# A change to a kernel

A Trainium2 kernel in raw Bass. Each change is traced through the code before it is run; then its result is given, and at the end why.

## The inputs

From the reference program:

~~~python
kernel_name = 'mk_decoder_preln_d1_seqx_r8_c416c8'
~~~

The reference program's inputs, by name, type and shape:

~~~text
x: float32 [64, 64, 128]
ctx_1024: float32 [64, 64, 128]
mask_BxSxS2_if1: int32 [64, 64, 64]
L0_attn_wq: float32 [128, 128]
L0_attn_bq: float32 [128]
L0_attn_wk: float32 [128, 128]
L0_attn_bk: float32 [128]
L0_attn_wv: float32 [128, 128]
L0_attn_bv: float32 [128]
L0_attn_wo: float32 [128, 128]
L0_attn_bo: float32 [128]
L0_xattn_qw: float32 [128, 128]
L0_xattn_qb: float32 [128]
L0_xattn_kw: float32 [128, 128]
L0_xattn_kb: float32 [128]
L0_xattn_vw: float32 [128, 128]
L0_xattn_vb: float32 [128]
L0_xattn_ow: float32 [128, 128]
L0_xattn_ob: float32 [128]
L0_ffn_centroids: float32 [8, 128]
L0_ffn_ln_g: float32 [8, 128]
L0_ffn_ln_b: float32 [8, 128]
L0_ffn_w1: float32 [8, 512, 128]
L0_ffn_b1: float32 [8, 512]
L0_ffn_w2: float32 [8, 128, 512]
L0_ffn_b2: float32 [8, 128]
~~~

## The kernel

This version passes the check below. Parts that the changes do not touch are left out, as marked.

~~~python
import concourse.bass as bass
from concourse import mybir
from contextlib import ExitStack
B, S, D, H = 64, 64, 128, 16
HD = D // H
E, F = 8, 512
P = 128
T = B * S
NT = T // P
CHUNK = 512
UNITS = CHUNK // P
SEQS = CHUNK // S
NCH = T // CHUNK
# ... lines 14 to 18 left out
FT = 40
FU = 10
RING = 5
# ... lines 22 to 27 stand in the diff
C_ID, C_TRI, C_COS, C_SIN = 0, 128, 256, 320
# ... lines 29 to 35 stand in the diff
                  w1t, w2t, b1c, b2, out):
    f32, f16, bf16, i32 = mybir.dt.float32, mybir.dt.float16, mybir.dt.bfloat16, mybir.dt.int32
    ALU, ACT, AX = mybir.AluOpType, mybir.ActivationFunctionType, mybir.AxisListType
    es = ExitStack()
    with es:
        def sb(name, shape, dt=f32):
# ... lines 42 to 49 stand in the diff
        negid = sb("negid", [P, P], bf16)
        idb = sb("idb", [P, P], bf16)
        dupid = [sb(f"dupid{b}", [P, 2, S], bf16) for b in range(2)]
        sel16 = sb("sel16", [P, 2, 2, GROUPS, STK], f16)
        ones = sb("ones", [P, P])
        minus_half = sb("minus_half", [P, UNITS])
        eps_col = sb("eps_col", [P, UNITS])
# ... lines 57 to 65 left out
        wpack = sb("wpack", [P, E, WCOLS])
# ... lines 67 to 83 left out
        spare_pool = sb("spare_pool", [P, FU])
# ... lines 85 to 95 left out
        on = sb("on", [P, H, HD])
# ... lines 97 to 99 left out
        def late_sb(i, *dims):
            size = 1
            for d in dims:
                size *= d
# ... lines 104 to 112 stand in the diff
        r2 = sb("r2", [P, UNITS])
# ... lines 114 to 138 stand in the diff
        hT = [late_sb(i, FC, P) for i in range(2)]
        yt = [late_sb(2, D + 1) for i in range(RING)]
        bank = [es.enter_context(nc.psum_tensor(f"bank{i}", [P, 512], f32)) for i in range(8)]
        bankA, bankB, bankO, bankY, bankP = bank[0:2], bank[2:4], bank[4], bank[5], bank[6:8]
        w_in, x_in, c_in = sem("w_in"), [sem("x_in0"), sem("x_in1")], [sem("c_in0"), sem("c_in1")]
        m_in, madd_ok = [sem("m_in0"), sem("m_in1")], sem("madd_ok")
        ffw_in, w1_in = sem("ffw_in"), sem("w1_in")
        sel_zero = sem("sel_zero")
        setup_dve, setup_pool = sem("setup_dve"), sem("setup_pool")
        v9_zero, v9_ok = sem("v9_zero"), sem("v9_ok")
        bo_mm, bo_done = sem("bo_mm"), sem("bo_done")
        spare, ln_own, ln_stats, rstd_own, rstd_ok = sem("spare"), sem("ln_own"), sem("ln_stats"), sem("rstd_own"), sem("rstd_ok")
        xn_ok, xb_ok = sem("xn_ok"), sem("xb_ok")
        p_mm, p_read = sem("p_mm"), [sem("p_read0"), sem("p_read1")]
        rope_ok, hi_ok, lo_ok = sem("rope_ok"), sem("hi_ok"), sem("lo_ok")
        kbd_ok = sem("kbd_ok")
        a_mm, mx_ok, b_mm, exp_ok, pv_mm = sem("a_mm"), sem("mx_ok"), sem("b_mm"), sem("exp_ok"), sem("pv_mm")
        rden_ok, on_ok, ot_mm, ot_ok, wo_mm, res_ok = (sem("rden_ok"), sem("on_ok"), sem("ot_mm"), sem("ot_ok"),
                                                       sem("wo_mm"), sem("res_ok"))
        b1_mm, b1_ok = sem("b1_mm"), sem("b1_ok")
# ... lines 159 to 174 stand in the diff
        START = 1
# ... lines 176 to 182 stand in the diff
        CROSS_ITEMS = [n for step in STEPS_CROSS for part in step for n in part]
        def items(k):
            return SELF_ITEMS if k % PH < 2 else CROSS_ITEMS
        def step_items(k, u, when):
            return (STEPS_SELF if k % PH < 2 else STEPS_CROSS)[u][when]
# ... lines 188 to 194 stand in the diff
        def place(k, item):
            return sum(len(items(j)) for j in range(k)) + items(k).index(item)
        def pbank(k, item):
            return place(k, item) % 2
        def written(it, k, item):
            return it * BODY_USES + (place(k, item) + 1)
        def earlier_read(it, k, item):
            return it * (BODY_USES // 2) + place(k, item) // 2
        def read_out(it, k, item):
            return it * (BODY_USES // 2) + (place(k, item) // 2 + 1)
        block = es.enter_context(nc.Block())
        @block.sync
        def _(sp):
# ... lines 208 to 233 left out
            for e in range(E):
                sp.dma_start(wpack[:, e, F:2 * F].rearrange("p (c d) -> p c d", c=FC),
                             w2t[e, :, :].rearrange("(c p) d -> p c d", p=P)).then_inc(ffw_in, 16)
                sp.dma_start(wpack[:, e, 2 * F + FC:WCOLS], b2[e:e + 1, :].to_broadcast([P, D])).then_inc(ffw_in, 16)
            with sp.Fori(0, ITERS - 1) as it:
                for k in range(2):
                    row = ((it + 1) * 2 + k) * CHUNK
                    sp.wait_ge(xn_ok, it * PH + (k + 3))
                    load_x(row, k)
                    sp.wait_ge(p_mm, written(it, k + 2, "C"))
                    load_ctx(row, k + 2)
                    sp.wait_ge(madd_ok, it * 2 + (k + 1))
# ... lines 246 to 256 stand in the diff
                sp.dma_start(wb[r][:, :], wflat[:, bass.ds(col, WCOLS)]).then_inc(wb_in[r], 16)
            def next_tiles(i, last):
                for j in range(FU):
                    sp.wait_ge(y_ok, i * FU + (j + 1 + Y0))
# ... lines 261 to 264 left out
            with sp.Fori(0, FT // FU - 1) as i:
                next_tiles(i, False)
            next_tiles(FT // FU - 1, True)
# ... lines 268 to 274 stand in the diff
                sp.dma_start(out[c * CHUNK:(c + 1) * CHUNK, :].rearrange("(u p) d -> p u d", p=P),
                             x2[:, 4 * c:4 * c + 4, :]).then_inc(out_done, 16)
            sp.wait_ge(out_done, 16 * (NT // 4))
# ... lines 278 to 286 stand in the diff
                        pe.wait_ge(p_mm, written(it, k, name) - 1)
                        pe.sem_inc(p_mm, 1)
                    return
                par, bk = k % 2, bankP[pbank(k, name)]
                if place(k, name) > 1 or k > 0:
                    pe.wait_ge(p_read[pbank(k, name)], earlier_read(it, k, name))
# ... lines 293 to 302 left out
                elif name[0] == "S":
                    part, g = "KQ".index(name[1]), int(name[2])
# ... lines 305 to 318 left out
                    last = nc.tensor.matmul(bk[:, :].rearrange("p (b s) -> p b s", b=SEQS), w[:, wi, :], (xnT if name[0] == "Q" else src)[:, :, 0, :], start=True, stop=True)
                last.then_inc(p_mm, 1)
            UB = PH * UNITS
            def bank_for(it, k, name):
                kk, nm = finish_place(it, k, name)
                pe.wait_ge(p_read[pbank(kk, nm)], earlier_read(it, kk, nm))
                return bankP[pbank(kk, nm)]
            def transpose_rows(it, k):
                bk = bank_for(it, k, "L")
                pe.wait_ge(xl_ok, finished(it, k))
                for u in range(UNITS):
                    last = nc.tensor.transpose(bk[:, u * P:(u + 1) * P], xl[:, u, :], ident)
                last.then_inc(p_mm, 1)
            def affinity(it, k):
                bk = bank_for(it, k, "A")
                kl, nl = finish_place(it, k, "L")
                pe.wait_ge(p_read[pbank(kl, nl)], read_out(it, kl, nl))
# ... lines 336 to 341 stand in the diff
                    pe.wait_ge(madd_ok, it * 2 + (k - 1))
                if u < 2:
                    pe.wait_ge(kbd_ok, it * (PH * 2) + (2 * k + u + 1))
                if u == 0:
                    for name in ("SQ2", "SQ3"):
                        pe.wait_ge(p_read[pbank(k, name)], read_out(it, k, name))
# ... lines 348 to 362 left out
            def scores_t(it, k, u, b):
                par = k % 2
# ... lines 365 to 426 left out
            def phase(it, k, last=False):
                for u in range(UNITS):
# ... lines 429 to 438 left out
                        item(it, k + 1, name)
                    if ahead or u < UNITS - 1:
# ... lines 441 to 449 stand in the diff
                        item(it, k + 1, name)
            phase(0, 0)
            with pe.Fori(0, ITERS - 1) as it:
                for k in range(1, PH + 1):
                    phase(it, k)
            for k in range(1, PH):
                phase(ITERS - 1, k, k == PH - 1)
            out_transpose(ITERS - 1, PH - 1, UNITS - 1)
# ... lines 458 to 467 stand in the diff
            def up_t(i, j):
                pe.wait_ge(xt_in[j % RING], i * (FU // RING * 16) + (j // RING + 1) * 16)
                pe.wait_ge(xtT_ok, i * FU + (j - 1 + XT0))
                nc.tensor.transpose(bankA[j % 2][:, 0:P], xt[j % RING][:, 0:D], ident).then_inc(xtT_mm, 1)
# ... lines 472 to 504 left out
        def _(act):
# ... lines 506 to 527 left out
            def values(it, k, name):
# ... lines 529 to 533 left out
                for t in range(2):
                    half = slice(t * S, (t + 1) * S)
                    ins = nc.scalar.activation(v9[k % 2][half, 4 * j:4 * j + 4, :, t, 0:HD], src[half, :, :, t, :], ACT.Copy)
                ins.then_inc(p_read[pbank(k, name)], 1)
            def stack(it, k, name):
                bk, g = bankP[pbank(k, name)], int(name[2])
# ... lines 540 to 542 left out
            def copy_rows_t(it, k):
                kk, nm = finish_place(it, k, "L")
# ... lines 545 to 551 left out
            def prepare(it, k, names):
                for name in names:
# ... lines 554 to 563 left out
                    elif name in ("V0", "V1"):
                        values(it, k, name)
            act.wait_ge(bo_mm, 1)
            nc.scalar.activation(bo_eff[:, :, :].rearrange("p a d -> p (a d)"), bankY[:, 0:2 * P], ACT.Copy).then_inc(bo_done, 1)
# ... lines 568 to 577 stand in the diff
                    ahead = not last
                    exps(it, k, u, 0)
                    if ahead and u == 2:
                        prepare(it, k + 1, ["K"])
# ... lines 582 to 593 left out
            with act.Fori(0, ITERS - 1) as it:
                for k in range(1, PH + 1):
                    phase(it, k)
            for k in range(1, PH):
# ... lines 598 to 604 stand in the diff
                if j > 0:
                    act.wait_ge(h_mm, i * FU + (j - 1 + START))
                nc.scalar.activation(xtT[j % 2][:, :], bankA[j % 2][:, 0:P], ACT.Copy).then_inc(xtT_ok, 1)
            def hidden_act(i, j):
                act.wait_ge(h_mm, i * FU + (j + 1 + START))
                act.wait_ge(y_mm, i * FU + (j - 1 + Y0))
                for c in range(2):
                    ins = nc.scalar.activation(hT[j % 2][:, c, :], bankB[j % 2][:, c * P:(c + 1) * P], ACT.Relu,
# ... lines 613 to 624 left out
        def _(dve):
            UB = PH * UNITS
            for s in (on_ok, res_ok):
                dve.sem_inc(s, START)
# ... lines 629 to 631 left out
            for i in range(2):
                for t in range(2):
                    ins = nc.vector.memset(v9[i][t * S:(t + 1) * S, :, :, t, HD], 1.0)
            ins.then_inc(v9_ok, 1)
# ... lines 636 to 641 stand in the diff
                for t in range(2):
                    nc.vector.tensor_copy(dupid[b][:, t, :], cst[:, C_ID + b * S:C_ID + (b + 1) * S]).then_inc(setup_dve, 1)
            dve.wait_ge(sel_zero, 1)
            for part, blocks in enumerate((((0, 2), (1,)), ((0, 1), (2,)))):
                for hl in range(2):
                    for blk in blocks[hl]:
                        ins = nc.vector.tensor_copy(sel16[:, part, hl, :, 32 * blk:32 * blk + 32],
                                                    ident.rearrange("p (g r) -> p g r", g=GROUPS))
            ins.then_inc(setup_dve, 1)
            def rows(k, u):
                return (xin if k % PH < 2 else x1)[k % 2][:, u, :]
            def row_stats(it, k, u):
# ... lines 654 to 658 left out
                ins = nc.vector.bn_stats(stats[:, u, :], rows(k, u))
                if u == UNITS - 1:
                    ins.then_inc(ln_own, 1)
            def moments(it, k):
                dve.wait_ge(ln_own, it * PH + (k + 1))
                nc.vector.memset(scratch[:, 0:1], 0.0).then_inc(spare, 1)
                for u in range(UNITS):
                    ins = nc.vector.bn_aggr(mv[:, u, :], stats[:, u, :])
                ins.then_inc(ln_stats, 1)
            def norm(it, k):
# ... lines 669 to 671 left out
                for u in range(UNITS):
                    ins = nc.vector.tensor_scalar(xn[:, u, :], rows(k, u), mv[:, u, 0:1], rstd[:, u:u + 1], ALU.subtract, ALU.mult)
# ... lines 674 to 721 left out
                nc.vector.tensor_copy((ks if name[1] == "K" else qs[k % 2])[:, g, :], bk[0:STK, :])\
# ... lines 723 to 744 left out
            def out_stats(it, k, u):
                dve.wait_ge(res_ok, it * UB + (k * UNITS + u + 1 + START))
                nc.vector.memset(scratch[:, 1:2], 0.0).then_inc(spare, 1)
                ins = nc.vector.bn_stats(stat3[:, u, :], x2[:, bass.ds(it * (2 * UNITS) + ((k % 2) * UNITS + u), 1), :]
# ... lines 749 to 751 left out
            def out_moments(it, k):
                dve.wait_ge(mv3_own, finished(it, k))
                nc.vector.memset(scratch[:, 2:3], 0.0).then_inc(spare, 1)
                for u in range(UNITS):
                    ins = nc.vector.bn_aggr(mv3[:, u, :], stat3[:, u, :])
                ins.then_inc(mv3_ok, 1)
            def third_norm(it, k):
                dve.wait_ge(b1_mm, 1)
                dve.wait_ge(scaled, 1)
                dve.wait_ge(xhat_ok, finished(it, k) - 1 + START)
                dve.wait_ge(base_ok, finished(it, k) - 1 + START)
                dve.wait_ge(r_ok, finished(it, k))
                for u in range(UNITS):
                    ins = nc.vector.tensor_scalar(xl[:, u, :], x2[:, bass.ds(it * (2 * UNITS) + ((k - 3) * UNITS + u), 1), :]
# ... lines 766 to 777 stand in the diff
                else:
                    out_stats(it, pk, pu)
            def phase(it, k, last=False, more=True):
                for u in range(UNITS):
                    ahead = not last
                    pk, pu = (k, u - 1) if u else (k - 1, UNITS - 1)
                    if k or u:
                        copy_out_t(it, pk, pu)
                        residual(it, pk, pu)
                    if ahead and u == 2 and (k + 1) % PH < 2:
                        rotate(it, k + 1, "Q")
                        rotate(it, k + 1, "Qr")
                    if ahead and u == UNITS - 1:
# ... lines 791 to 796 stand in the diff
                        moments(it, k + 1)
                    normalise(it, k, u)
                    if k > 2 and u == 0:
# ... lines 800 to 807 stand in the diff
                        if u == 1 and (k + 1) % PH < 2:
                            rotate(it, k + 1, "K")
                            rotate(it, k + 1, "Kr")
                        if u == 1 and (k + 1) % PH > 1:
                            mask_terms(it, k + 1)
                        if u == 2 and (k + 2) % PH < 2 and more:
                            for v in range(UNITS):
# ... lines 815 to 820 stand in the diff
            with dve.Fori(0, ITERS - 1) as it:
                for k in range(1, PH + 1):
                    phase(it, k)
            for k in range(1, PH):
                phase(ITERS - 1, k, k == PH - 1, False)
            copy_out_t(ITERS - 1, PH - 1, UNITS - 1)
            residual(ITERS - 1, PH - 1, UNITS - 1)
# ... lines 828 to 872 stand in the diff
            dve.wait_ge(sig_ok, 1)
            chained(nc.vector.tensor_scalar(amax[:, :], alpha[:, :], 1.0, None, ALU.add))
            chained(nc.vector.reciprocal(alpha[:, :], amax[:, :]))
            dve.sem_inc(relu_dve, Y0)
            dve.sem_inc(y_ok, Y0)
            def hidden(i, j):
                dve.wait_ge(h_mm, i * FU + (j + 1 + START))
                dve.wait_ge(y_mm, i * FU + (j - 1 + Y0))
                for c in range(2, FC):
                    ins = nc.vector.tensor_scalar(hT[j % 2][:, c, :], bankP[j % 2][:, (c - 2) * P:(c - 1) * P],
# ... lines 883 to 898 left out
            with dve.Fori(1, FT // FU - 1) as i:
                tiles(i, False, False)
            tiles(FT // FU - 1, False, True)
# ... lines 902 to 908 stand in the diff
            UB = PH * UNITS
            pool.sem_inc(base_ok, START)
            nc.gpsimd.memset(minus_half[:, :], -0.5)
            nc.gpsimd.memset(eps_col[:, :], EPS)
# ... lines 913 to 929 stand in the diff
                pool.wait_ge(ln_stats, it * PH + (k + 1))
                if k > 0:
                    pool.wait_ge(xn_ok, it * PH + k)
                nc.gpsimd.tensor_tensor(ve[:, :], mv[:, :, 1], eps_col[:, :], ALU.add).then_inc(rstd_own, 1)
# ... lines 934 to 960 left out
            def deviations(it, k):
                count = [(k - 3) * 5]
                def chained(ins):
                    count[0] += 1
                    ins.then_inc(r_own, 1)
                    pool.wait_ge(r_own, it * 10 + count[0])
                pool.wait_ge(mv3_ok, finished(it, k))
# ... lines 968 to 970 left out
                chained(nc.gpsimd.tensor_tensor(rtmp[:, :], rtmp[:, :], mv3[:, :, 1], ALU.mult))
                chained(nc.gpsimd.tensor_tensor(rtmp[:, :], rtmp[:, :], eps_col[:, :], ALU.add))
                pool.wait_ge(xhat_ok, finished(it, k) - 1 + START)
                nc.gpsimd.tensor_tensor(r2[:, :], rtmp[:, :], minus_half[:, :], ALU.pow).then_inc(r_ok, 1)
            def add_rows(it, k):
# ... lines 976 to 981 stand in the diff
                if k > 2:
                    deviations(it, k)
                if not last:
                    low(it, k + 1, 0)
# ... lines 986 to 994 stand in the diff
            for k in range(1, PH):
# ... lines 996 to 1007 stand in the diff
                    nc.gpsimd.tensor_tensor(spare_pool[:, j:j + 1], eps_col[:, 0:1], eps_col[:, 0:1], ALU.add).then_inc(yt_taken, 1)
                    pool.indirect_dma_start(ys_dram, bass.IndirectOffsetOnAxis(ap=yt[j % RING][:, D:D + 1].bitcast(i32), axis=0),
                                            yt[j % RING][:, 0:D], None).then_inc(yt_out[j % RING], 16)
def kernel(**inputs):
    import numpy as np
# ... lines 1013 to 1019 left out
    bq, bk = a["L0_attn_bq"], a["L0_attn_bk"]
    bias_cols = np.stack([bq, bq[rot], bk, bk[rot], a["L0_xattn_qb"], a["L0_xattn_kb"]], axis=1)
    consts = np.zeros((P, C_END), np.float32)
# ... lines 1023 to 1025 left out
    freqs = np.arange(S, dtype=np.float32)[:, None] * inv_freq[None, :]
    emb = np.concatenate([freqs, freqs], axis=-1)
    sign = np.where(np.arange(HD) < HD // 2, -1.0, 1.0)
    consts[:, C_COS:C_COS + S] = np.tile(np.cos(emb).T, (H, 1))
    consts[:, C_SIN:C_SIN + S] = np.tile((np.sin(emb) * sign).T, (H, 1))
# ... lines 1031 to 1042 stand in the diff
        "bo_rows": np.stack([a["L0_attn_bo"], a["L0_xattn_ob"]])[None],
        "consts": consts, "centro": a["L0_ffn_centroids"].T, "ln_g": a["L0_ffn_ln_g"].T, "ln_b": a["L0_ffn_ln_b"].T,
        "w1t": a["L0_ffn_w1"].transpose(0, 2, 1), "w2t": a["L0_ffn_w2"].transpose(0, 2, 1),
        "b1c": a["L0_ffn_b1"].reshape(E, FC, P).transpose(2, 0, 1), "b2": a["L0_ffn_b2"],
# ... lines 1047 to 1056 left out
~~~

## The check

Each version is built for the chip and then run in the instruction-level simulator with its race detector on. The run must end, and the outputs must be finite and agree with the reference within bounds. A version can fail by a data race, a semaphore race, a deadlock, NaN or inf, wrong values, a read of memory that it has not written, or a refusal by the build. The simulator fills memory that was never written with NaN and refuses most reads of bytes that still belong to an earlier tile. The race detector takes semaphore waits and drains, with what follows from them, as order. Queue order serves between TensorE's matmuls and transposes, except in the row-tile case below; on another engine it does not order a compute instruction's write after an earlier compute instruction's read, whatever the distance. It also counts as data races, when nothing orders them, two engines on one PSUM bank and 32-partition quadrant, reads included; two matmuls from different row tiles of one tiling mode into one bank and quadrant; and two Pool instructions in which different Q7 cores both read or both write the same 16 partitions, the cores being counted from each operand's start partition. A wait on an engine's compute instruction covers its earlier compute instructions. Most reads of SBUF or PSUM bytes last written under another tensor's name are refused, padding included.

## Change 1, to the kernel above

~~~diff
--- before.py
+++ after.py
@@ -22,6 +22,9 @@
 EPS = 1e-5
 MASKED = -2.0 ** 40
 SCALE = HD ** -0.5
+CAP = T + P
+SPARE = FT - NT
+PADS = (E + SPARE) * P
 WCOLS = F + F + FC + D
 PH = 4
 ITERS = NCH // 2
@@ -29,7 +32,8 @@
 C_MASK = 384
 C_RANK = 388
 C_SEG = 396
-C_IOTA = C_SEG + E * NT
+C_REGION = C_SEG + E * UNITS
+C_IOTA = C_REGION + E
 C_END = C_IOTA + FT
 (WQ, WQR, WK, WKR, WV, WO, XQ, XK, XV, XO) = range(10)
 def decoder_layer(nc, x, tok_ids, pad_ids, ctx_in, mask_q, mask_k, wts, bias_cols, bv_cols, bo_rows, consts, centro, ln_g, ln_b,
@@ -42,8 +46,8 @@
             return es.enter_context(nc.sbuf_tensor(name, shape, dt))
         def sem(name):
             return es.enter_context(nc.semaphore(name))
-        xs_dram = nc.dram_tensor("sorted_in", (FT * P, D + 1), f32, kind="Internal").ap()
-        ys_dram = nc.dram_tensor("results", (T + FT * P, D), f32, kind="Internal").ap()
+        xs_dram = nc.dram_tensor("sorted_in", (E * CAP + SPARE * P, D + 1), f32, kind="Internal").ap()
+        ys_dram = nc.dram_tensor("results", (T + PADS, D), f32, kind="Internal").ap()
         cst = sb("cst", [P, C_END])
         ident = cst[:, C_ID:C_ID + P]
         tri = cst[:, C_TRI:C_TRI + P]
@@ -104,9 +108,10 @@
             got, late[i] = late[i][:, 0:size], late[i][:, size:]
             return got if len(dims) == 1 else got.rearrange("p (a b) -> p a b", a=dims[0])
         x2 = sb("x2", [P, NT, D])
-        pads = sb("pads", [P, FT])
+        pads = sb("pads", [P, E + SPARE])
         toks = sb("toks", [P, NT])
-        xhat = sb("xhat", [P, NT, D + 1])
+        xhat = [sb(f"xhat{i}", [P, UNITS, D + 1]) for i in range(2)]
+        ybuf = wpack[:, :, :].rearrange("p e c -> p (e c)")[:, 0:NT * D].rearrange("p (t d) -> p t d", d=D)
         stat3 = sb("stat3", [P, UNITS, 6])
         mv3 = sb("mv3", [P, UNITS, 2])
         r1 = sb("r1", [P, UNITS])
@@ -114,25 +119,34 @@
         rtmp = sb("rtmp", [P, UNITS])
         xl = late_sb(2, UNITS, D)
         xlT = late_sb(2, UNITS, P)
-        aff = late_sb(2, NT, E)
-        amax = late_sb(0, NT)
-        alpha = late_sb(0, NT)
-        eq = late_sb(1, NT, E)
-        sel = late_sb(0, NT)
-        oh = late_sb(1, E, NT)
-        pre = late_sb(1, E, NT)
-        tot = late_sb(1, E, NT)
-        inc = late_sb(1, E, NT)
+        aff = sb("aff", [P, UNITS, E])
+        amaxc = sb("amaxc", [P, UNITS])
+        eq = sb("eq", [P, UNITS, E])
+        eqr = sb("eqr", [P, UNITS, E])
+        sel = sb("sel", [P, UNITS])
+        oh = sb("oh", [P, E, UNITS])
+        inc = sb("inc", [P, E, UNITS])
+        row = [sb(f"row{i}", [P, E, UNITS]) for i in range(4)]
+        carry = sb("carry", [P, E])
+        posf = sb("posf", [P, UNITS])
+        pos = [sb(f"pos{i}", [P, UNITS], i32) for i in range(2)]
+        amax = sb("amax", [P, NT])
+        alpha = sb("alpha", [P, NT])
+        count = sb("count", [P, E])
         gt = late_sb(0, NT)
         gt2 = late_sb(1, E, NT)
         ntile = sb("ntile", [P, E])
         tinc = sb("tinc", [P, E])
-        texc = sb("texc", [P, E])
-        posf = late_sb(0, NT)
-        pos = sb("pos", [P, NT], i32)
+        delta = sb("delta", [P, E])
         geq = late_sb(1, FT, E)
+        gdel = late_sb(1, FT, E)
         etf = late_sb(0, FT)
+        etm = late_sb(0, FT)
+        trf = late_sb(0, FT)
         et = sb("et", [P, FT], i32)
+        trow = sb("trow", [P, FT], i32)
+        padrow = sb("padrow", [P, E], i32)
+        padsrc = late_sb(0, E, D + 1)
         wb = [kbd_mem[i // 3][:, (i % 3) * 2 * WCOLS:(i % 3 + 1) * 2 * WCOLS].bitcast(f32) for i in range(4)] + [late_sb(2, WCOLS)]
         xt = [late_sb(0, D + 1) for i in range(RING)]
         xtT = [late_sb(1, P) for i in range(2)]
@@ -159,16 +173,17 @@
         mv3_own, mv3_ok, r_own, r_ok = sem("mv3_own"), sem("mv3_ok"), sem("r_own"), sem("r_ok")
         xl_ok = sem("xl_ok")
         xhat_ok, base_ok = sem("xhat_ok"), sem("base_ok")
-        route, amax_ok, sig_ok, oh_ok, rank_mm, rank_ok, et_ok = (sem("route"), sem("amax_ok"), sem("sig_ok"), sem("oh_ok"),
+        table, route, amax_ok, sig_ok, oh_ok, rank_mm, rank_ok, et_ok = (sem("table"), sem("route"), sem("amax_ok"), sem("sig_ok"), sem("oh_ok"),
                                                                   sem("rank_mm"), sem("rank_ok"), sem("et_ok"))
-        zeroed, scattered, scaled = sem("zeroed"), sem("scattered"), sem("scaled")
+        scattered, scaled = [sem("scattered0"), sem("scattered1")], sem("scaled")
+        route2, pads_ok, pad_out, tok_ok, pos_seen = sem("route2"), sem("pads_ok"), sem("pad_out"), sem("tok_ok"), sem("pos_seen")
         wb_in = [sem(f"wb_in{r}") for r in range(RING)]
         xt_in = [sem(f"xt_in{r}") for r in range(RING)]
         yt_out = [sem(f"yt_out{r}") for r in range(RING)]
         xtT_mm, xtT_ok, h_mm, relu_act, relu_dve, y_mm, y_ok = (sem("xtT_mm"), sem("xtT_ok"), sem("h_mm"), sem("relu_act"),
                                                                 sem("relu_dve"), sem("y_mm"), sem("y_ok"))
         yg_in = [sem(f"yg_in{c}") for c in range(NT // 4)]
-        pad_in, tok_in, yt_taken = sem("pad_in"), sem("tok_in"), sem("yt_taken")
+        pad_in, yt_taken = sem("pad_in"), sem("yt_taken")
         out_ok, out_done = sem("out_ok"), sem("out_done")
         B1_COL = H * (HD + 1)
         wflat = wpack[:, :, :].rearrange("p e c -> p (e c)")
@@ -176,7 +191,7 @@
         EXP0, PV0 = 2, 4
         XT0, RELU0, Y0 = 2, 2, 4
         STEPS_SELF = [[[], [], []], [[], ["T"], ["K", "Kr"]], [["Q", "Qr"], [], ["SK0", "SK1", "SK2", "SK3"]],
-                      [["SQ0", "SQ1", "SQ2", "SQ3", "L"], [], ["A", "V0"]], [["V1"]]]
+                      [["SQ0", "SQ1", "SQ2", "SQ3", "L"], ["A"], ["V0", "R"]], [["V1"]]]
         STEPS_CROSS = [[[], [], []], [[], ["C", "T"], ["K"]], [["Q"], [], ["SK0", "SK1", "SK2", "SK3"]],
                        [["SQ0", "SQ1", "SQ2", "SQ3"], [], ["V0"]], [["V1"]]]
         SELF_ITEMS = [n for step in STEPS_SELF for part in step for n in part]
@@ -188,7 +203,7 @@
         BODY_USES = 2 * len(SELF_ITEMS) + 2 * len(CROSS_ITEMS)
         def finish_place(it, k, name):
             if isinstance(it, int) and it == ITERS - 1:
-                return PH, {"L": "T", "A": "K"}[name] if k < PH else {"L": "Kr", "A": "Q"}[name]
+                return PH, {"L": "T", "A": "K", "R": "Kr"}[name] if k < PH else {"L": "Q", "A": "Qr", "R": "SK0"}[name]
             return k + 1, name
         def finished(it, k):
             return it * 2 + (k - 2)
@@ -246,11 +261,18 @@
                     load_masks(row, k + 2)
             sp.wait_ge(ffw_in, 16 * (1 + 2 * E))
             sp.wait_ge(scaled, 1)
-            sp.wait_ge(scattered, 16 * NT)
+            sp.wait_ge(pads_ok, 1)
+            sp.wait_ge(tok_ok, 1)
+            for e in range(E):
+                first = sp.value_load(padrow[0:1, e:e + 1], min_val=e * CAP, max_val=e * CAP + T)
+                sp.dma_start(xs_dram[bass.ds(first, P), :], padsrc[:, e, :]).then_inc(pad_out, 16)
+            for par in range(2):
+                sp.wait_ge(scattered[par], 16 + ITERS * 16 * UNITS)
+            sp.wait_ge(pad_out, 16 * E)
             sp.wait_ge(et_ok, 1)
             sp.wait_ge(b1_ok, 1)
             def load_tile(tile, r):
-                row = sp.snap(tile * P)
+                row = sp.value_load(trow[0:1, bass.ds(tile, 1)], min_val=0, max_val=E * CAP + (SPARE - 1) * P)
                 expert = sp.value_load(et[0:1, bass.ds(tile, 1)], min_val=0, max_val=E - 1)
                 col = sp.snap(expert * WCOLS)
                 sp.dma_start(xt[r][:, :], xs_dram[bass.ds(row, P), :]).then_inc(xt_in[r], 16)
@@ -268,7 +290,7 @@
             for r in range(RING):
                 sp.wait_ge(yt_out[r], FT // RING * 16)
             for c in range(NT // 4):
-                sp.dma_start(xhat[:, 4 * c:4 * c + 4, 0:D],
+                sp.dma_start(ybuf[:, 4 * c:4 * c + 4, :],
                              ys_dram[c * CHUNK:(c + 1) * CHUNK, :].rearrange("(u p) d -> p u d", p=P)).then_inc(yg_in[c], 16)
             for c in range(NT // 4):
                 sp.wait_ge(out_ok, 4 * c + 4)
@@ -278,9 +300,9 @@
         @block.tensor
         def _(pe):
             def item(it, k, name):
-                if name in "LA":
+                if name in "LAR":
                     if k > PH - 1:
-                        (transpose_rows if name == "L" else affinity)(it, k - 1)
+                        {"L": transpose_rows, "A": affinity, "R": ranks}[name](it, k - 1)
                     else:
                         pe.wait_ge(p_read[pbank(k, name)], earlier_read(it, k, name))
                         pe.sem_inc(p_read[pbank(k, name)], 1)
@@ -336,6 +358,12 @@
                 for u in range(UNITS):
                     last = nc.tensor.matmul(bk[:, u * E:(u + 1) * E], xlT[:, u, :], cT[:, :], start=True, stop=True)
                 last.then_inc(p_mm, 1)
+            def ranks(it, k):
+                bk = bank_for(it, k, "R")
+                pe.wait_ge(oh_ok, finished(it, k))
+                ohf = oh[:, :, :].rearrange("p e t -> p (e t)")
+                nc.tensor.matmul(bk[:, 0:E * UNITS], tri, ohf, start=True, stop=True)
+                nc.tensor.matmul(bk[:, E * UNITS:2 * E * UNITS], ones[:, :], ohf, start=True, stop=True).then_inc(p_mm, 1)
             def scores(it, k, u):
                 par = k % 2
                 if u == 0 and k % PH > 1:
@@ -441,9 +469,11 @@
                         scores(it, k + (u + 1) // UNITS, (u + 1) % UNITS)
                     for name in step_items(k + 1, u, 1) if ahead else ():
                         item(it, k + 1, name)
+                    if last and u == 3:
+                        affinity(it, k)
                     attend(it, k, u)
                     if last and u == 3:
-                        affinity(it, k)
+                        ranks(it, k)
                     if u == 0:
                         item(it, k, "V1")
                     for name in step_items(k + 1, u, 2) if ahead else ():
@@ -458,10 +488,7 @@
             out_project(ITERS - 1, PH - 1, UNITS - 1)
             transpose_rows(ITERS - 1, PH)
             affinity(ITERS - 1, PH)
-            pe.wait_ge(oh_ok, 1)
-            nc.tensor.matmul(bankP[0][:, 0:E * NT], tri, oh[:, :, :].rearrange("p e t -> p (e t)"), start=True, stop=True)
-            nc.tensor.matmul(bankP[1][:, 0:E * NT], ones[:, :], oh[:, :, :].rearrange("p e t -> p (e t)"),
-                             start=True, stop=True).then_inc(rank_mm, 1)
+            ranks(ITERS - 1, PH)
             pe.wait_ge(on_ok, NT * 2 + START)
             hidden_bias(E // 2, E)
             pe.wait_ge(b1_ok, 1)
@@ -568,10 +595,9 @@
             act.wait_ge(v9_ok, 1)
             prepare(0, 0, items(0)[:-1])
             def expert_rows(it, k):
+                act.wait_ge(scattered[k - 3], it * (16 * UNITS) + 16)
                 for u in range(UNITS):
-                    ins = nc.scalar.activation(
-                        xhat[:, bass.ds(it * (2 * UNITS) + ((k - 3) * UNITS + u), 1), 0:D].rearrange("p a d -> p (a d)"),
-                        xl[:, u, :], ACT.Copy, scale=r2[:, u:u + 1])
+                    ins = nc.scalar.activation(xhat[k - 3][:, u, 0:D], xl[:, u, :], ACT.Copy, scale=r2[:, u:u + 1])
                 ins.then_inc(xhat_ok, 1)
             def phase(it, k, last=False):
                 for u in range(UNITS):
@@ -598,7 +624,7 @@
                 phase(ITERS - 1, k, k == PH - 1)
             copy_rows_t(ITERS - 1, PH)
             expert_rows(ITERS - 1, PH)
-            act.wait_ge(amax_ok, 1)
+            act.wait_ge(amax_ok, NCH)
             nc.scalar.activation(alpha[:, :], amax[:, :], ACT.Exp, scale=-1.0).then_inc(sig_ok, 1)
             def copy_tile_t(i, j):
                 act.wait_ge(xtT_mm, i * FU + (j + 1))
@@ -636,6 +662,7 @@
             nc.vector.memset(sel16[:, :, :, :, :], 0.0).then_inc(sel_zero, 1)
             nc.vector.memset(ones[:, :], 1.0).then_inc(setup_dve, 1)
             dve.wait_ge(w_in, 80)
+            nc.vector.tensor_copy(carry[:, :], cst[:, C_REGION:C_REGION + E])
             nc.vector.tensor_scalar(negid[:, :], ident, -1.0, None, ALU.mult).then_inc(setup_dve, 1)
             nc.vector.tensor_copy(idb[:, :], ident).then_inc(setup_dve, 1)
             for b in range(2):
@@ -766,12 +793,50 @@
                                                   .rearrange("p a d -> p (a d)"), mv3[:, u, 0:1], r1[:, u:u + 1],
                                                   ALU.subtract, ALU.mult)
                 ins.then_inc(xl_ok, 1)
-            def copy_affinity(it, k):
+            STEPS_A, STEPS_R = 4, 7
+            def first_expert(it, k):
+                n = [0]
+                def chained(ins):
+                    n[0] += 1
+                    ins.then_inc(route, 1)
+                    dve.wait_ge(route, it * (2 * STEPS_A) + ((k - 3) * STEPS_A + n[0]))
                 kk, nm = finish_place(it, k, "A")
                 dve.wait_ge(p_mm, written(it, kk, nm))
-                nc.vector.tensor_copy(aff[:, bass.ds(it * (2 * UNITS) + (k - 3) * UNITS, UNITS), :],
-                                      bankP[pbank(kk, nm)][:, 0:UNITS * E].rearrange("p (u e) -> p u e", e=E))\
+                nc.vector.tensor_copy(aff[:, :, :], bankP[pbank(kk, nm)][:, 0:UNITS * E].rearrange("p (u e) -> p u e", e=E))\
                     .then_inc(p_read[pbank(kk, nm)], 1)
+                dve.wait_ge(p_read[pbank(kk, nm)], read_out(it, kk, nm))
+                chained(nc.vector.tensor_reduce(amaxc[:, :], aff[:, :, :], AX.X, ALU.max))
+                chained(nc.vector.tensor_tensor(eq[:, :, :], aff[:, :, :], amaxc[:, :].unsqueeze(2).broadcast_to([P, UNITS, E]), ALU.is_ge))
+                chained(nc.vector.tensor_tensor(eqr[:, :, :], eq[:, :, :],
+                                                cst[:, C_RANK:C_RANK + E].unsqueeze(1).broadcast_to([P, UNITS, E]), ALU.mult))
+                chained(nc.vector.tensor_reduce(sel[:, :], eqr[:, :, :], AX.X, ALU.max))
+                nc.vector.tensor_tensor(oh[:, :, :], sel[:, :].unsqueeze(1).broadcast_to([P, E, UNITS]),
+                                        cst[:, C_RANK:C_RANK + E].unsqueeze(2).broadcast_to([P, E, UNITS]), ALU.is_equal).then_inc(oh_ok, 1)
+                nc.vector.tensor_copy(amax[:, bass.ds(it * (2 * UNITS) + (k - 3) * UNITS, UNITS)], amaxc[:, :]).then_inc(amax_ok, 1)
+            def positions(it, k):
+                n = [0]
+                def chained(ins):
+                    n[0] += 1
+                    ins.then_inc(route2, 1)
+                    dve.wait_ge(route2, it * (2 * STEPS_R) + ((k - 3) * STEPS_R + n[0]))
+                kk, nm = finish_place(it, k, "R")
+                bk = bankP[pbank(kk, nm)]
+                flat = [r[:, :, :].rearrange("p e t -> p (e t)") for r in row]
+                pre, tot = bk[:, 0:E * UNITS], bk[:, E * UNITS:2 * E * UNITS]
+                dve.wait_ge(p_mm, written(it, kk, nm))
+                chained(nc.vector.tensor_tensor_scan(inc[:, :, :].rearrange("p e t -> p (e t)"), cst[:, C_SEG:C_SEG + E * UNITS],
+                                                     tot, 0.0, ALU.mult, ALU.add))
+                chained(nc.vector.tensor_tensor(flat[0], inc[:, :, :].rearrange("p e t -> p (e t)"), tot, ALU.subtract))
+                nc.vector.tensor_tensor(flat[1], flat[0], pre, ALU.add).then_inc(p_read[pbank(kk, nm)], 1)
+                dve.wait_ge(p_read[pbank(kk, nm)], read_out(it, kk, nm))
+                chained(nc.vector.tensor_tensor(row[2][:, :, :], row[1][:, :, :], carry[:, :].unsqueeze(2).broadcast_to([P, E, UNITS]), ALU.add))
+                chained(nc.vector.tensor_tensor(carry[:, :], carry[:, :], inc[:, :, UNITS - 1], ALU.add))
+                chained(nc.vector.tensor_tensor(row[3][:, :, :], row[2][:, :, :], oh[:, :, :], ALU.mult))
+                chained(nc.vector.tensor_reduce(posf[:, :], row[3][:, :, :].rearrange("p e t -> p t e"), AX.X, ALU.add))
+                dve.wait_ge(scattered[k - 3], it * (16 * UNITS) + 16)
+                chained(nc.vector.tensor_copy(xhat[k - 3][:, :, D:D + 1].rearrange("p t d -> p (t d)").bitcast(i32),
+                                              toks[:, bass.ds(it * (2 * UNITS) + (k - 3) * UNITS, UNITS)].bitcast(i32)))
+                nc.vector.tensor_copy(pos[k - 3][:, :], posf[:, :]).then_inc(rank_ok, 1)
             def stats_unit(it, pk, pu):
                 if pk % PH < 2:
                     row_stats(it, pk + 2, pu)
@@ -791,6 +856,8 @@
                         mask_keys(it, k + 1, False)
                     if ahead or u < UNITS - 1:
                         maxima(it, k + (u + 1) // UNITS, (u + 1) % UNITS)
+                    if k > 2 and u == 3:
+                        first_expert(it, k)
                     if k or u:
                         stats_unit(it, pk, pu)
                     if ahead and u == 0:
@@ -800,8 +867,6 @@
                         out_moments(it, k)
                     if k > 2 and u == 2:
                         third_norm(it, k)
-                    if k > 2 and u == 3:
-                        copy_affinity(it, k)
                     if ahead:
                         if u == 0:
                             norm(it, k + 1)
@@ -815,6 +880,8 @@
                                 row_stats(it, k + 2, v)
                         if u == UNITS - 1:
                             mask_keys(it, k + 1, True)
+                    if k > 2 and u == 3:
+                        positions(it, k)
             for u in range(UNITS):
                 row_stats(0, 1, u)
             phase(0, 0)
@@ -828,45 +895,30 @@
             stats_unit(ITERS - 1, PH - 1, UNITS - 1)
             out_moments(ITERS - 1, PH)
             third_norm(ITERS - 1, PH)
-            copy_affinity(ITERS - 1, PH)
+            first_expert(ITERS - 1, PH)
+            positions(ITERS - 1, PH)
             step = [0]
             def chained(ins):
                 step[0] += 1
-                ins.then_inc(route, 1)
-                dve.wait_ge(route, step[0])
-            kk, nm = finish_place(ITERS - 1, PH, "A")
-            dve.wait_ge(p_read[pbank(kk, nm)], read_out(ITERS - 1, kk, nm))
-            nc.vector.tensor_reduce(amax[:, :], aff[:, :, :], AX.X, ALU.max).then_inc(amax_ok, 1)
-            dve.wait_ge(amax_ok, 1)
-            chained(nc.vector.tensor_tensor(eq[:, :, :], aff[:, :, :], amax[:, :].unsqueeze(2).broadcast_to([P, NT, E]), ALU.is_ge))
-            chained(nc.vector.tensor_tensor(eq[:, :, :], eq[:, :, :], cst[:, C_RANK:C_RANK + E].unsqueeze(1).broadcast_to([P, NT, E]),
-                                            ALU.mult))
-            chained(nc.vector.tensor_reduce(sel[:, :], eq[:, :, :], AX.X, ALU.max))
-            nc.vector.tensor_tensor(oh[:, :, :], sel[:, :].unsqueeze(1).broadcast_to([P, E, NT]),
-                                    cst[:, C_RANK:C_RANK + E].unsqueeze(2).broadcast_to([P, E, NT]), ALU.is_equal).then_inc(oh_ok, 1)
-            dve.wait_ge(rank_mm, 1)
-            nc.vector.tensor_copy(pre[:, :, :].rearrange("p e t -> p (e t)"), bankP[0][:, 0:E * NT])
-            chained(nc.vector.tensor_copy(tot[:, :, :].rearrange("p e t -> p (e t)"), bankP[1][:, 0:E * NT]))
-            chained(nc.vector.tensor_tensor_scan(inc[:, :, :].rearrange("p e t -> p (e t)"), cst[:, C_SEG:C_SEG + E * NT],
-                                                 tot[:, :, :].rearrange("p e t -> p (e t)"), 0.0, ALU.mult, ALU.add))
+                ins.then_inc(table, 1)
+                dve.wait_ge(table, step[0])
+            nc.vector.tensor_copy(padrow[:, :], carry[:, :]).then_inc(pads_ok, 1)
+            chained(nc.vector.tensor_tensor(count[:, :], carry[:, :], cst[:, C_REGION:C_REGION + E], ALU.subtract))
             chained(nc.vector.tensor_scalar(gt[:, :], cst[:, C_IOTA:C_IOTA + NT], float(P), None, ALU.mult))
-            chained(nc.vector.tensor_tensor(gt2[:, :, :], inc[:, :, NT - 1].unsqueeze(2).broadcast_to([P, E, NT]),
+            chained(nc.vector.tensor_tensor(gt2[:, :, :], count[:, :].unsqueeze(2).broadcast_to([P, E, NT]),
                                             gt[:, :].unsqueeze(1).broadcast_to([P, E, NT]), ALU.is_gt))
             chained(nc.vector.tensor_reduce(ntile[:, :], gt2[:, :, :], AX.X, ALU.add))
             chained(nc.vector.tensor_tensor_scan(tinc[:, :], ones[:, 0:E], ntile[:, :], 0.0, ALU.mult, ALU.add))
-            chained(nc.vector.tensor_tensor(texc[:, :], tinc[:, :], ntile[:, :], ALU.subtract))
-            chained(nc.vector.tensor_tensor(inc[:, :, :], inc[:, :, :], tot[:, :, :], ALU.subtract))
-            chained(nc.vector.tensor_tensor(inc[:, :, :], inc[:, :, :], pre[:, :, :], ALU.add))
-            chained(nc.vector.scalar_tensor_tensor(inc[:, :, :], texc[:, :].unsqueeze(2).broadcast_to([P, E, NT]), float(P),
-                                                   inc[:, :, :], ALU.mult, ALU.add))
-            chained(nc.vector.tensor_tensor(inc[:, :, :], inc[:, :, :], oh[:, :, :], ALU.mult))
-            chained(nc.vector.tensor_reduce(posf[:, :], inc[:, :, :].rearrange("p e t -> p t e"), AX.X, ALU.add))
-            nc.vector.tensor_copy(pos[:, :], posf[:, :]).then_inc(rank_ok, 1)
             chained(nc.vector.tensor_tensor(geq[:, :, :], cst[:, C_IOTA:C_IOTA + FT].unsqueeze(2).broadcast_to([P, FT, E]),
                                             tinc[:, :].unsqueeze(1).broadcast_to([P, FT, E]), ALU.is_ge))
             chained(nc.vector.tensor_reduce(etf[:, :], geq[:, :, :], AX.X, ALU.add))
-            chained(nc.vector.tensor_scalar(etf[:, :], etf[:, :], float(E - 1), None, ALU.min))
-            nc.vector.tensor_copy(et[:, :], etf[:, :]).then_inc(et_ok, 1)
+            chained(nc.vector.tensor_scalar(etm[:, :], etf[:, :], float(E - 1), None, ALU.min))
+            nc.vector.tensor_copy(et[:, :], etm[:, :])
+            chained(nc.vector.tensor_scalar(delta[:, :], ntile[:, :], -float(P), float(CAP), ALU.mult, ALU.add))
+            chained(nc.vector.tensor_tensor(gdel[:, :, :], geq[:, :, :], delta[:, :].unsqueeze(1).broadcast_to([P, FT, E]), ALU.mult))
+            chained(nc.vector.tensor_reduce(trf[:, :], gdel[:, :, :], AX.X, ALU.add))
+            chained(nc.vector.scalar_tensor_tensor(trf[:, :], cst[:, C_IOTA:C_IOTA + FT], float(P), trf[:, :], ALU.mult, ALU.add))
+            nc.vector.tensor_copy(trow[:, :], trf[:, :]).then_inc(et_ok, 1)
             dve.wait_ge(b1_mm, 2)
             nc.vector.tensor_tensor(wpack[:, :, 2 * F:2 * F + FC], bankO[:, B1_COL:B1_COL + E * FC].rearrange("p (e c) -> p e c", e=E),
                                     b1raw[:, :, :], ALU.add).then_inc(b1_ok, 1)
@@ -902,7 +954,7 @@
             dve.wait_ge(base_ok, NCH + START)
             for t in range(NT):
                 dve.wait_ge(yg_in[t // 4], 16)
-                nc.vector.scalar_tensor_tensor(x2[:, t, :], xhat[:, t, 0:D], alpha[:, t:t + 1], x2[:, t, :],
+                nc.vector.scalar_tensor_tensor(x2[:, t, :], ybuf[:, t, :], alpha[:, t:t + 1], x2[:, t, :],
                                                ALU.mult, ALU.add).then_inc(out_ok, 1)
         @block.gpsimd
         def _(pool):
@@ -913,17 +965,15 @@
             more = x2[:, :, :].rearrange("p t d -> p (t d)")[:, 0:(FT - NT) * (D + 1)].rearrange("p (t d) -> p t d", d=D + 1)
             pool.dma_start(pads[:, :].bitcast(i32), pad_ids).then_inc(pad_in, 16)
             pool.dma_start(toks[:, :].bitcast(i32), tok_ids).then_inc(pad_in, 16)
-            nc.gpsimd.memset(xhat[:, :, 0:D], 0.0)
             nc.gpsimd.memset(more[:, :, 0:D], 0.0)
             pool.wait_ge(pad_in, 32)
-            for rows_of, first, count in ((xhat, 0, NT), (more, NT, FT - NT)):
-                last = nc.gpsimd.tensor_copy(rows_of[:, 0:count, D:D + 1].rearrange("p t d -> p (t d)").bitcast(i32),
-                                             pads[:, first:first + count].bitcast(i32))
-            last.then_inc(setup_pool, 1)
+            nc.gpsimd.tensor_copy(more[:, :, D:D + 1].rearrange("p t d -> p (t d)").bitcast(i32), pads[:, E:E + SPARE].bitcast(i32))\
+                .then_inc(setup_pool, 1)
             pool.wait_ge(setup_pool, 1)
-            for rows_of, first, count in ((xhat, 0, NT), (more, NT, FT - NT)):
-                pool.dma_start(xs_dram[first * P:(first + count) * P, :].rearrange("(u p) d -> p u d", p=P),
-                               rows_of[:, 0:count, :]).then_inc(zeroed, 16)
+            for half in range(2):
+                part = slice(half * SPARE // 2, (half + 1) * SPARE // 2)
+                pool.dma_start(xs_dram[E * CAP + part.start * P:E * CAP + part.stop * P, :].rearrange("(u p) d -> p u d", p=P),
+                               more[:, part, :]).then_inc(scattered[half], 16)
             def rows(k):
                 return (xin if k % PH < 2 else x1)[k % 2]
             def prepare_rows(it, k):
@@ -976,6 +1026,15 @@
                 pool.wait_ge(xl_ok, finished(it, k))
                 part = x2[:, bass.ds(it * (2 * UNITS) + (k - 3) * UNITS, UNITS), :]
                 nc.gpsimd.tensor_tensor(part, part, xl[:, :, :], ALU.add).then_inc(base_ok, 1)
+            def scatter(it, k):
+                pool.wait_ge(xhat_ok, finished(it, k) + START)
+                nc.gpsimd.tensor_tensor(spare_pool[:, 0:1], eps_col[:, 0:1], eps_col[:, 0:1], ALU.add).then_inc(pos_seen, 1)
+                pool.wait_ge(rank_ok, finished(it, k))
+                nc.gpsimd.tensor_tensor(spare_pool[:, 1:2], eps_col[:, 0:1], eps_col[:, 0:1], ALU.add).then_inc(pos_seen, 1)
+                for u in range(UNITS):
+                    pool.indirect_dma_start(xs_dram, bass.IndirectOffsetOnAxis(ap=pos[k - 3][:, u:u + 1], axis=0),
+                                            xhat[k - 3][:, u, :], None).then_inc(scattered[k - 3], 16)
+                pool.wait_ge(pos_seen, finished(it, k) * 2)
             def phase(it, k, last=False):
                 if not last:
                     prepare_rows(it, k + 1)
@@ -986,9 +1045,8 @@
                     low(it, k + 1, 1)
                 if k > 2:
                     add_rows(it, k)
+                    scatter(it, k)
             phase(0, 0)
-            pool.wait_ge(zeroed, 32)
-            nc.gpsimd.tensor_copy(xhat[:, :, D:D + 1].rearrange("p t d -> p (t d)").bitcast(i32), toks[:, :].bitcast(i32)).then_inc(tok_in, 1)
             with pool.Fori(0, ITERS - 1) as it:
                 for k in range(1, PH + 1):
                     phase(it, k)
@@ -996,12 +1054,10 @@
                 phase(ITERS - 1, k, k == PH - 1)
             deviations(ITERS - 1, PH)
             add_rows(ITERS - 1, PH)
-            pool.wait_ge(xhat_ok, NCH + START)
-            pool.wait_ge(tok_in, 1)
-            pool.wait_ge(rank_ok, 1)
-            for t in range(NT):
-                pool.indirect_dma_start(xs_dram, bass.IndirectOffsetOnAxis(ap=pos[:, t:t + 1], axis=0), xhat[:, t, :], None)\
-                    .then_inc(scattered, 16)
+            scatter(ITERS - 1, PH)
+            nc.gpsimd.memset(padsrc[:, :, 0:D], 0.0)
+            nc.gpsimd.tensor_copy(padsrc[:, :, D:D + 1].rearrange("p t d -> p (t d)").bitcast(i32), pads[:, 0:E].bitcast(i32))\
+                .then_inc(tok_ok, 1)
             with pool.Fori(0, FT // FU) as i:
                 for j in range(FU):
                     pool.wait_ge(y_ok, i * FU + (j + 1 + Y0))
@@ -1031,12 +1087,13 @@
     for s in range(GH):
         consts[:, C_MASK + s] = (np.arange(P) % 32) // HD == s
     consts[:, C_RANK:C_RANK + E] = E - np.arange(E)
-    consts[:, C_SEG:C_SEG + E * NT] = np.arange(E * NT) % NT != 0
+    consts[:, C_SEG:C_SEG + E * UNITS] = np.arange(E * UNITS) % UNITS != 0
+    consts[:, C_REGION:C_REGION + E] = CAP * np.arange(E)
     consts[:, C_IOTA:C_IOTA + FT] = np.arange(FT)
     arrays = {
         "x": a["x"].reshape(T, D),
         "tok_ids": np.arange(T, dtype=np.int32).reshape(NT, P).T,
-        "pad_ids": T + np.arange(FT * P, dtype=np.int32).reshape(FT, P).T,
+        "pad_ids": T + np.arange(PADS, dtype=np.int32).reshape(-1, P).T,
         "ctx": a["ctx_1024"].reshape(T, D),
         "mask_q": a["mask_BxSxS2_if1"].reshape(T, S), "mask_k": a["mask_BxSxS2_if1"].transpose(0, 2, 1).reshape(T, S), "wts": wts, "bias_cols": bias_cols,
         "bv_cols": np.stack([a["L0_attn_bv"], a["L0_xattn_vb"]], axis=1),
~~~

### Trace

1. The hunks, in order.
- Constants CAP = T+P = 4224, SPARE = 8, PADS = 2048. `C_SEG` shrinks to E*UNITS, `C_REGION` is new.
- DRAM `xs_dram` gets one region of CAP rows per expert plus 1024 spare rows; `ys_dram` shrinks.
- `pads` is [P,16], `xhat` becomes two chunk buffers, `ybuf` lies on `wpack`.
- Routing tiles shrink to one chunk; `carry`, `row`, `pos[2]`, `trow`, `padrow` and `padsrc` are new.
- Semaphores: `zeroed` and `tok_in` go; `scattered` becomes a pair; `table`, `route2`, `pads_ok`, `pad_out`, `tok_ok`, `pos_seen` are new.
- Self steps get item R; `finish_place` is remapped.
- SP: pad DMAs at run-time rows, `trow` loads, `ybuf` gather.
- PE: `ranks` per chunk. ACT: `expert_rows` waits on `scattered`. DVE: `first_expert` and `positions` per chunk, then the tile table.
- Pool: setup without the `xhat` zeroing, two spare DMAs, `scatter` per chunk, no wait after `phase(0, 0)`, `padsrc` fill at the end.
- Host: constants and ids.

2. PSUM uses. SELF_ITEMS is T,K,Kr,Q,Qr,SK0-3,SQ0-3,L,A,V0,R,V1 = 18, CROSS_ITEMS 14, so BODY_USES = 64, even, and the bank parity is the same in each trip. In a self item list L is place 13 (bank parity 1), A 14, V0 15, R 16. The starts of phases lie at 18, 36, 50, 64, all even. A waits for SQ3's read, R waits for A's read, V0 waits for L's read through `earlier_read`. In the last trip k=3 takes places T,K,Kr of PH and k=4 takes Q,Qr,SK0: six places in succession. These counts agree.

3. Can PE and DVE block each other at u=3? PE issues scores, then A, then `attend`, V0, R. DVE runs `maxima`, then `first_expert` (needs A), then stats and normalise, then `positions` (needs R). R needs `oh_ok`, which `first_expert` gives first. In the last body phase `affinity` stands before `attend` and `ranks` after it, with DVE in the same order. The printed lines form no cycle.

4. Rank arithmetic. `bk[:, 0:32]` holds the triangular product and `bk[:, 32:64]` the totals. The scan resets at each fourth column, `inc - tot + pre + carry` gives the row, and `carry` starts at CAP*e. Each vector instruction has at most one PSUM tensor: the scan takes `tot`, flat[0] takes `tot`, flat[1] takes `pre`. Legal. The chained count is 7: scan, subtract, row[2], carry, row[3], reduce, toks copy; STEPS_R = 7. First_expert chains 4; STEPS_A = 4. Both match.

5. Reuse of `xhat[par]` and `pos[par]`. `scattered[par]` gets 16 from setup and 64 per trip. A wait for it*64+16 is exactly the sum of everything issued before: 16 at trip 0, 80 at trip 1, 208 at trip 3. SP's final target is 16+4*64 = 272. A full sum means all have landed, so these buffers are closed.

6. `ybuf` on `wpack`: SP gathers only after all `yt_out` reach FT//RING*16, and every result needs its weights loaded and used. The tensor name is unchanged. The weight reads are over by then.

7. Tile table. `delta` = CAP - 128*ntile; summing over finished experts and adding 128*tile gives the tile's row in its region. For tiles past all experts it gives E*CAP + 128*(tile - total), within the spare area. Total tiles are at most 39, since 4096 rows over 8 experts leave fewer than 8 partial tiles, and at least 32, so at most 8 are spare. Each count is integral and below 2^24.

8. Pad writes: SP reads `padrow` after `pads_ok`, and `padsrc` after `tok_ok`, which covers the memset. They start at the end of each region, and real rows lie below. SP waits `pad_out` and both `scattered` before loading tiles. `padsrc` sits in late memory whose earlier tenant is in left-out lines; that cannot be judged.

9. The removed Pool wait. Before, after `phase(0, 0)` stood `pool.wait_ge(zeroed, 32)`, covering the two DMAs reading the zero sources, one of which is `more`. `more` is still `x2[...]` with `0:(FT-NT)*(D+1)` = 1032 fp32 per partition, i.e. x2 tiles 0 to 7 and 8 elements of tile 8. The new DMAs read it: half 0 reads elements 0-515 (tiles 0-3 and a bit of 4), half 1 reads 516-1031. They increment `scattered[0]` and `scattered[1]`. Who waits on these before x2 is written?

10. The first writes of x2. `out_stats(it, k, u)` waits `res_ok` and reads tile `it*8 + (k%2)*4 + u`, so x2 tile 0 is produced by the cross residual of k=2, u=0, trip 0, executed on DVE at phase 2, u=1. Tiles 4-7 follow from k=3. The residual's body is left out, but the reader fixes that the tile is filled before its statistics.

11. The waits on `scattered`. ACT's `expert_rows(0, 3)` waits `scattered[0] >= 16`, but it scales `xl`, made by `third_norm(0, 3)` from x2 tiles 0-3 already written. DVE's `positions(0, 3)` is at the end of phase 3, u=3. SP's is at the end. For half 1, tile 4 is written at DVE phase 3, u=1, while the first wait on `scattered[1]` is in trip 0's k=4. Could a left-out line wait? `scattered` was one semaphore before and is a list now, and `zeroed` no longer exists, so an unchanged line can name neither usefully.

12. Does another signal stand in? `setup_pool` is incremented by the tensor_copy before the DMAs, so it shows only that `more` was filled. Later Pool compute increments say nothing about a DMA's data: as the Trainium skill's DMA page says, the ordering an author has is the completion semaphore, and only its full increment counts. So before this change the Pool wait reached the residual through Pool's work for phase 2; now nothing reaches it.

13. Result: the spare-row DMA reads of x2 tiles 0-7 and the DVE writes of the same bytes are unordered. In time the DMAs would normally have finished long before, so values would likely be right, yet the detector counts waits, not distance.

14. Weighing: counts, banks and arithmetic hold. The x2 read-then-overwrite is certain in every schedule by order, and it comes in the first trip, ahead of any doubt about `padsrc`. The forecast is a data race on `x2`.

Verdict before the run: it fails with a data race (chance of passing: 12 in 100).

### Result

The version failed with a data race.

~~~text
RaceCondition: Single-core race (core 0)
WRITE(x2) without proper synchronization with prior op READ(x2) that updates scattered0 to 16, but this WRITE only waited on scattered0 >= 0. The prior op is SDMA packets on SWDGE queue 0 (qPoolDynamic) engines 0,1,2,3,4,5,6,7,8,9,10,11,12,13,14,15 (#2 on engine 0).
Prior Instruction I-7639 :  PL DMACopy wait:S[setup_pool]>=1 out=[dt.float32@sorted_in_set+4359168:[[129, 128], [16512, 4], [1, 129]]] in=[dt.float32@x2_set:[[4096, 128], [129, 4], [1, 129]]] queue=qPoolDynamic mode=Copy oob_is_err=True cce_op=AluOpType.bypass single_packet=False ant_dge_precooked=False  update:S[scattered0]+=16
Current Instruction I-6265 : DVE TensorTensor out=[dt.float32@x2_set:R[DVE_tmp_6272][[4096, 128], [1, 128]]] in=[dt.float32@bank5_set+128:[[512, 128], [1, 128]], dt.float32@xb0_set:[[512, 128], [1, 128]]] op=AluOpType.add  update:S[res_ok]++1
~~~

## Trying a fix

Steps 9 to 13 found this: I-7639 is the half-0 spare-row read of `more`, I-6265 the first residual write to x2. Both spare DMAs, on `scattered0` and `scattered1`, need a completed wait on Pool before its phase-2 work, where the `zeroed` wait stood.

~~~diff
--- before.py
+++ after.py
@@ -1048,4 +1048,6 @@
                     scatter(it, k)
             phase(0, 0)
+            for half in range(2):
+                pool.wait_ge(scattered[half], 16)
             with pool.Fori(0, ITERS - 1) as it:
                 for k in range(1, PH + 1):
~~~

Pool's later increments, on which the phase-2 scores and so the residual likely depend, now follow both reads of `more`. Each wait counts exactly 16, and every later increment of the pair is issued by Pool after it, so no semaphore race arises. No deadlock follows, since the two DMAs wait on nothing later. The remaining risk is a hidden fault, above all in `padsrc`, whose earlier tenant is not printed. Chance of passing: 77 in 100.

The patched version passed the check.

The run confirms that Pool waits on both halves close the race; not run on a chip. This cures it: Pool enters its loop only after both spare DMAs are done, as the `zeroed` wait had it for the earlier pair. "first residual write" is an inference: the x2 address is a register and the residual's body is left out. "on Pool" is not a must: DVE could wait before that residual. "likely depend" leans on left-out lines.

## Why change 1 failed

The deciding rule is the Trainium skill's DMA page's: only the full completion count shows that a DMA is done. Before the change, Pool's `zeroed` wait stood ahead of `prepare_rows(0, 2)`, on which phase 2 likely depends. A chip has the same gap: a late DMA would copy x2 values into column D's row ids, and, if the left-out lines carry column D from `xt` to `yt`, the result scatter would use them as addresses. With two phases between, that is improbable; not run.

The trace in hindsight. The forecast was right, by the real cause; steps 9 to 12 decided it. One reason is false, in step 7: eight partial tiles can occur, one per expert. Their rows sum to a multiple of 128, so at most 39 tiles are needed and the bound stands. Recounted: 18 and 14 items, BODY_USES 64, 4 and 7 chained steps, waits 16, 80 and 208 with a final 272.

Step 10 inferred the residual's write from the statistics, its body being left out; the message confirms a DVE write of x2 that increments `res_ok`, but not which tile it is. Step 12's account of the earlier protection through Pool's phase 2 work also leans partly on left-out lines. Step 8 also misplaces the pad writes: they start where `carry` ends, at the end of each region's filled rows, not at the end of the region. It left the earlier tenant of `padsrc` open; the patched version passes with it unchanged, which settles it for the check only.

To carry over. When a change drops or moves a wait for DMAs, list every buffer those DMAs read, including views of buffers filled later. For each one, find a wait for the full count, on the writer or on an engine whose later signal the writer awaits, before its first overwrite by an engine.
